# A change to a kernel

A Trainium2 kernel in raw Bass. Each change is traced through the code before it is run; then its result is given, and at the end why.

## The inputs

From the reference program:

~~~python
kernel_name = 'mk_decoder_preln_d1_seqx_r4_8d1f09'
~~~

The reference program's inputs, by name, type and shape:

~~~text
x: float32 [32, 112, 512]
ctx_1024: float32 [32, 375, 256]
mask_BxS2_bf1: bool [32, 375]
L0_attn_Wq: float32 [512, 512]
L0_attn_bq: float32 [512]
L0_attn_Wk: float32 [512, 64]
L0_attn_bk: float32 [64]
L0_attn_Wv: float32 [512, 64]
L0_attn_bv: float32 [64]
L0_attn_Wo: float32 [512, 512]
L0_attn_bo: float32 [512]
L0_xattn_Wq: float32 [512, 2048]
L0_xattn_Wk: float32 [256, 1024]
L0_xattn_Wv: float32 [256, 1024]
L0_xattn_Wo: float32 [2048, 512]
L0_ffn_wg: float32 [512, 8]
L0_ffn_W: float32 [8, 512, 512]
L0_ffn_b: float32 [8, 512]
~~~

## The kernel

This version passes the check below. Parts that the changes do not touch are left out, as marked.

~~~python
from contextlib import ExitStack, contextmanager
import numpy as np
import concourse.bass as bass
from concourse import mybir
F32 = mybir.dt.float32
F32R = mybir.dt.float32r
I32 = mybir.dt.int32
U32 = mybir.dt.uint32
ALU = mybir.AluOpType
ACT = mybir.ActivationFunctionType
AX = mybir.AxisListType
P = 128
HI, LO = 0, 1
PASSES = ((HI, HI), (HI, LO), (LO, HI))
NEG = 1.0e30
class Turn:
    def __init__(self, at, reg=None):
        self.at, self.reg = at, reg
    def count(self, per, more):
        if self.reg is None:
            return self.at * per + more
        return self.reg * per + (self.at * per + more)
    def before(self):
        return Turn(self.at - 1, self.reg)
# ... lines 25 to 32 left out
    def sem(name):
        used.append(nc.alloc_semaphore(name=f"{phase}_{name}"))
        return used[-1]
# ... lines 36 to 38 left out
class Fills:
# ... lines 40 to 46 left out
    def which(self, turn):
        if turn.reg is None and turn.at < 0:
            return "head"
        if turn.reg is None and turn.at == 0:
            return "first"
        if turn.reg is None and turn.at == self.turns:
            return "tail"
        return "last" if turn.reg is None and turn.at == self.turns - 1 else "full"
    def before(self, turn, kinds=None):
        def number(which):
            return sum(kinds is None or f[0] in kinds for f in self.flat(which))
        which = self.which(turn)
# ... lines 59 to 65 left out
    def until(self, turn, fill, kinds=None):
        flat = self.flat(self.which(turn))
        n = flat.index(fill) + 1
        return self.before(turn, kinds) + sum(kinds is None or f[0] in kinds for f in flat[:n])
# ... lines 70 to 76 left out
def window_attention(nc, B, T, x, Wq, bq, Wk, bk, Wv, bv, Wo, bo, x1, h2T, slots, rest):
    C = x.shape[2]
    KC = C // P
    WIN, D = 64, 32
    HEADS = C // D
    R0, R1 = WIN, T - WIN
    QT, KT = WIN // 2 + R1, WIN // 2 + WIN
    TB = 4
    TURNS = B // TB
    SCALE = float(1.0 / np.sqrt(D))
    EPS = 1e-5
# ... lines 88 to 97 stand in the diff
    LAST = [[f for f in fs if f[0] not in "NKQ"] for fs in FULL]
    TAIL = [[("O", 0), ("A", 0), ("M", 0)], [("O", 1), ("M", 1)], [("M", 2)]]
    fills = Fills(HEAD, FIRST, FULL, LAST, TAIL, TURNS, 4)
    AHEAD = [[0, 1], [2], [3], []]
    HALVED = "KQVWANM"
    def back(turn, s, n):
        return (turn, s - n) if s >= n else (turn.before(), s - n + TB)
    with ExitStack() as stack:
        def sb(name, shape, dt=F32):
            return stack.enter_context(nc.sbuf_tensor(f"w_{name}", shape, dt))
        sem = stack.enter_context(semaphores(nc, "w"))
        wq = sb("wq", [P, 2, KC, C], F32R)
        wk = sb("wk", [P, 2, KC, P], F32R)
        wv = sb("wv", [P, 2, KC, P], F32R)
        wo = sb("wo", [P, 2, KC, C], F32R)
        stage = sb("stage", [P, 2, 1024])
        bqs, bks, bvs = sb("bqs", [P, KC]), sb("bks", [P, 1]), sb("bvs", [P, 1])
        bos = sb("bos", [T, C])
        ident = sb("ident", [P, P])
        power = sb("power", [P, 1])
# ... lines 118 to 131 stand in the diff
        top = sb("top", [T, 2, HEADS // 2])
        total = sb("total", [T, 2, HEADS // 2])
        inv = sb("inv", [T, 2, HEADS // 2])
        st1, st2 = sb("st1", [T, 2, 6]), sb("st2", [T, 2, 6])
        R = slots.shape[1]
        blank = sb("blank", [P, 4, R])
# ... lines 138 to 140 left out
        def bank(name):
            return stack.enter_context(nc.psum_tensor(f"w_{name}", [P, 512], F32))
# ... lines 143 to 149 stand in the diff
        xr_in = [sem(f"xr_in{s}") for s in range(TB)]
        blank_made, blank_out = sem("blank_made"), sem("blank_out")
# ... lines 152 to 154 left out
        st2_ready, mv2_ready, rs2_ready, h2_ready = sem("st2"), sem("mv2"), sem("rs2"), sem("h2")
        ve1_ready, ve2_ready, pw1_ready, pw2_ready = sem("ve1"), sem("ve2"), sem("pw1"), sem("pw2")
        scores_ready, top_ready, less_ready, exp_ready = sem("scores"), sem("top"), sem("less"), sem("exp")
        total_ready, inv_ready, normed = sem("total"), sem("inv"), sem("normed")
# ... lines 159 to 164 stand in the diff
            for n in range(2):
                stages.append(([(w[n * half * P:(n + 1) * half * P, :].rearrange("(c p) n -> p c n", p=P), None)],
                               [dst[:, a, n * half:(n + 1) * half, :] for a in (HI, LO)], half))
# ... lines 168 to 176 stand in the diff
            def _(sp):
                def row(turn, s):
# ... lines 179 to 186 left out
                def load_xr(turn, s):
# ... lines 188 to 191 left out
                        sp.wait_ge(x1_out[s], turn.count(16, 0))
                        sp.nop(nofuse=True)
# ... lines 194 to 208 stand in the diff
                for e in range(2):
# ... lines 210 to 215 stand in the diff
                    sp.wait_ge(fill_done, fills.until(at, f))
                    sp.nop(nofuse=True)
                    sp.dma_start(x1[bass.ds(n, 1)].rearrange("a t c -> (a t) c"), xr[:, s, :]).then_inc(x1_out[s], 16)
                def store_h2(turn, s, at, f):
                    t = turn.count(TB * T, (s - 1) * T)
                    t = sp.snap(t) if turn.reg is not None else t
                    sp.wait_ge(fill_done, fills.until(at, f))
# ... lines 223 to 232 left out
                slots_t = slots.rearrange("(n p) r -> p n r", p=P)
                SLOTS = slots_t.shape[1]
                assert 4 * TURNS <= SLOTS < 4 * TURNS + 4
                def clear_slots(turn):
                    n = turn.count(4, 0)
                    n = sp.snap(n) if turn.reg is not None else n
                    sp.dma_start(slots_t[:, bass.ds(n, 4), :], blank[:]).then_inc(blank_out, 16)
                def turn_of(turn, last=False):
                    for s, fs in enumerate(fills.lists[fills.which(turn)]):
# ... lines 242 to 247 left out
                        stores(turn, s, fs)
                sp.wait_ge(blank_made, 2)
# ... lines 250 to 260 stand in the diff
                for s in range(2):
                    sp.wait_ge(h2_out[s], 32 * TURNS)
            B_ALL = 16 * (KC + 5)
            @block.gpsimd
            def _(pool):
                make_identity(pool, ident[:], ident_done)
                pool.wait_ge(power_ready, 1)
                def factors(turn, s, mv, rs, nb, mv_ready, ve_ready, pw_ready, rs_ready):
                    par = s % 2
                    pool.wait_ge(mv_ready, turn.count(TB, s + 1))
                    pool.nop(nofuse=True)
                    pool.tensor_scalar(rs[:, par, :], mv[:, par, 1:2], EPS, None, ALU.add).then_inc(ve_ready, 1)
                    pool.wait_ge(ve_ready, turn.count(TB, s + 1))
                    pool.nop(nofuse=True)
                    pool.tensor_tensor(rs[:, par, :], rs[:, par, :], power[0:T, :], ALU.pow).then_inc(pw_ready, 1)
# ... lines 276 to 283 left out
                def add_bias(turn, s):
                    pool.wait_ge(xr_in[s], turn.count(16, 16))
                    pool.nop(nofuse=True)
                    pool.tensor_tensor(xr[:, s, :], xr[:, s, :], bos[:], ALU.add).then_inc(biased, 1)
                def normalise(turn, s):
# ... lines 289 to 295 stand in the diff
                    first = turn.reg is None and turn.at == 0
                    for s in range(TB):
                        if not last:
                            for n in AHEAD[s]:
                                factors1(Turn(turn.at + 1, turn.reg), n)
                        normalise(turn, s)
                        if not (first and s < 1):
# ... lines 303 to 314 stand in the diff
                          base=B * T, channel_multiplier=1).then_inc(blank_made, 1)
                pool.wait_ge(b_in, B_ALL)
# ... lines 317 to 323 left out
            def places(f, b):
                kind, n = f
                if kind == "K":
                    src = b[:, 0:TB * KT].rearrange("p (b t) -> p b t", b=TB)
                    return [(src[D * j:D * (j + 1), :, 32 * w:32 * w + WIN],
                             *[kd[D * j:D * (j + 1), a, :, w, WIN * j:WIN * (j + 1)] for a in (HI, LO)],
                             bks[D * j:D * (j + 1), :]) for w in range(2) for j in range(4)]
                if kind == "Q":
                    src = b[:, 0:TB * QT].rearrange("p (b t) -> p b t", b=TB)
                    return [(src[:, :, 0:R0], *[qa[:, a, n, :, 0:R0] for a in (HI, LO)], bqs[:, n:n + 1]),
                            (src[:, :, WIN // 2:QT], *[qb[:, a, n, :, R0:T] for a in (HI, LO)], bqs[:, n:n + 1])]
                if kind == "W":
                    src = b[:, 0:TB * WIN].rearrange("p (b t) -> p b t", b=TB)
                    return [(src[WIN * g:WIN * (g + 1), :, D * g:D * (g + 1)],
                             *[vd[WIN * g:WIN * (g + 1), a, :, n, q, WIN * q + D * g:WIN * q + D * (g + 1)]
                               for a in (HI, LO)], None) for q in range(2) for g in range(2)]
                src = b[:, 0:KC * T].rearrange("p (c t) -> p c t", c=KC)
                if kind == "N":
                    return [(src, *[hT[:, a, :, n, :] for a in (HI, LO)], None)]
                if kind == "A":
                    par = (n - 1) % 2
                    return [(src, *[oT[:, par, a] for a in (HI, LO)], None)]
                batch = (n - 3) % TB
                return [(src, *[hs[:, batch // 2, a, :, (batch % 2) * T:(batch % 2 + 1) * T] for a in (HI, LO)], None)]
            @block.scalar
            def _(act):
                def fill(turn, f):
                    b = ps_f[fills.bank(turn, f)]
                    act.wait_ge(fill_ready, fills.until(turn, f))
                    if f[0] == "V":
                        src = b[0:WIN, 0:TB * KT].rearrange("p (b t) -> p b t", b=TB)[:, :, 0:WIN]
                        for e in range(2):
                            last = act.activation(vt[:, 0, :, e, :], src, ACT.Identity, bias=bvs[0:WIN, :])
                        last.then_inc(fill_hi, 1)
# ... lines 358 to 368 stand in the diff
                        act.wait_ge(probsT_ready, turn.count(8, 2 * s + u + 1))
                        act.activation(pT[:, HI, 4 * u:4 * u + 4, :],
                                       ps_t[u][:, 0:4 * T].rearrange("p (c t) -> p c t", c=4), ACT.Copy) \
                            .then_inc(pT_hi, 1)
# ... lines 373 to 385 stand in the diff
                    if at.reg is None and at.at < 0:
                        free = fills.until(at, ("N", s - 2)) if s >= 2 else None
                    elif s >= 2:
                        free = fills.until(at, ("N", s - 2))
                    else:
                        free = fills.until(at.before(), ("N", s + 2))
                    norm(turn, s, xa, rs1, nb1, h1, rs1_ready, free, h1_ready)
                def norm2(turn, s):
                    first = turn.reg is None and turn.at == 0
                    at, step = (turn, s + 1) if s + 1 < TB else (Turn(turn.at + 1, turn.reg), 0)
                    free = None if first and s < 2 else fills.until(at, ("M", step))
                    norm(turn, s, xr, rs2, nb2, h2, rs2_ready, free, h2_ready)
                def step(turn, s, fs, kinds):
                    first = turn.reg is None and turn.at == 0
                    if "T" in kinds and not (first and s < 1):
                        probsT(*back(turn, s, 1))
                    if not (first and s < 3):
# ... lines 403 to 434 stand in the diff
                turn_of(Turn(TURNS - 1))
                for s, fs in enumerate(TAIL):
                    step(Turn(TURNS), s, fs, "T" if s == 0 else "")
# ... lines 438 to 443 stand in the diff
                    dve.nop(nofuse=True)
                    dve.bn_aggr(mv[:, s % 2, :], st[:, s % 2, :]).then_inc(mv_ready, 1)
                def stats1(turn, s):
                    dve.wait_ge(xa_in[s], turn.count(16, 16))
                    if not (turn.reg is None and turn.at == 0 and s < 2):
                        dve.wait_ge(h1_ready, turn.count(TB, s - 1))
# ... lines 450 to 463 stand in the diff
                            last = dve.scalar_tensor_tensor(out=lo, in0=src, scalar=bias, in1=hi.bitcast(F32),
                                                            op0=ALU.add, op1=ALU.subtract)
# ... lines 466 to 473 left out
                def less_top(turn, s):
                    for u in range(2):
                        n = turn.count(8, 2 * s + u + 1)
                        scores = ps_s[u][0:T, :].rearrange("p (h k) -> p h k", k=WIN)
                        dve.wait_ge(scores_ready, n)
                        dve.tensor_reduce(top[:, u, :], scores, AX.X, ALU.max).then_inc(top_ready, 1)
# ... lines 480 to 495 stand in the diff
                    dve.tensor_tensor(xr[:, s, :], ps_f[fills.bank(at, f)][0:T, :], xr[:, s, :], ALU.add) \
                        .then_inc(fill_done, 1)
                    dve.wait_ge(fill_done, fills.until(at, f))
# ... lines 499 to 504 left out
                def step(turn, s, fs, kinds):
                    first = turn.reg is None and turn.at == 0
                    if "T" in kinds and not (first and s < 1):
# ... lines 508 to 518 stand in the diff
                        else:
                            fill(turn, f)
                def turn_of(turn):
                    for s, fs in enumerate(fills.lists[fills.which(turn)]):
                        step(turn, s, fs, "TS")
                for s in range(TB):
# ... lines 525 to 545 stand in the diff
                turn_of(Turn(TURNS - 1))
                for s, fs in enumerate(TAIL):
                    step(Turn(TURNS), s, fs, "T" if s == 0 else "")
            @block.tensor
            def _(pe):
# ... lines 551 to 555 left out
                def fill(turn, f):
                    kind, n = f
                    k = fills.free(turn, f)
                    if not (isinstance(k, int) and k == 0):
                        pe.wait_ge(fill_done, k)
                        if turn.reg is not None and (kind in "KOW" or (kind, n) == ("A", 0)):
                            pe.nop(nofuse=True)
                    out = ps_f[fills.bank(turn, f)]
                    if kind in "NM":
                        at, s = (Turn(turn.at + 1, turn.reg), n) if kind == "N" else back(turn, n, 3)
# ... lines 566 to 572 stand in the diff
                        if kind == "K":
                            pe.wait_ge(fill_done, fills.until(turn, ("N", TB - 1)))
# ... lines 575 to 580 left out
                    elif kind == "W":
                        pe.wait_ge(fill_done, fills.until(turn, ("V", 0)))
# ... lines 583 to 586 left out
                    elif kind == "A":
                        at, s = back(turn, n, 1)
                        pe.wait_ge(pT_lo, at.count(8, 2 * s + 2))
                        if s == 0:
                            pe.wait_ge(fill_done, fills.until(at, ("W", 1)))
# ... lines 592 to 597 left out
                    else:
                        at, s = back(turn, n, 2)
                        a_turn, a_step = (at, s + 1) if s + 1 < TB else (Turn(at.at + 1, at.reg), 0)
                        pe.wait_ge(fill_done, fills.until(a_turn, ("A", a_step)))
# ... lines 602 to 604 left out
                def scores(turn, s):
                    if s == 0:
                        pe.wait_ge(fill_done, fills.until(turn.before(), ("Q", KC - 1)))
                    for u in range(2):
                        if not (turn.reg is None and turn.at == 0 and s == 0):
                            pe.wait_ge(less_ready, turn.count(8, 2 * s + u - 1))
                        for m in range(2 * u, 2 * u + 2):
                            last = product(ps_s[u][0:T, (m % 2) * 4 * WIN:(m % 2 + 1) * 4 * WIN],
                                           [(q[:, a, m, s, :], kd[:, b_, s, w, :])
                                            for w, q in enumerate((qa, qb)) for a, b_ in PASSES])
                        last.then_inc(scores_ready, 1)
                def probsT(turn, s):
                    for u in range(2):
                        pe.wait_ge(normed, turn.count(8, 2 * s + u + 1))
                        if not (turn.reg is None and turn.at == 0 and s == 0):
# ... lines 620 to 626 stand in the diff
                    first = turn.reg is None and turn.at == 0
                    for s, fs in enumerate(fills.lists[fills.which(turn)]):
                        if not (first and s < 1):
                            probsT(*back(turn, s, 1))
                        scores(turn, s)
                        for f in fs:
# ... lines 633 to 642 stand in the diff
                turn_of(Turn(TURNS - 1))
                for s, fs in enumerate(TAIL):
                    if s == 0:
                        probsT(Turn(TURNS - 1), TB - 1)
                    for f in fs:
                        fill(Turn(TURNS), f)
def cross_attention(nc, half, B, T, S, h2T, ctx, mask, Wq, Wk, Wv, Wo, base, result):
    D = 128
    C = h2T.shape[1] * P
    KC = C // P
    CD = ctx.shape[2]
    CC = CD // P
    G = 4
# ... lines 656 to 659 left out
    WIDE = NKC * P
    assert 0 < SE - S or S % 2 == 0
    T2 = 2 * T
    TURNS = B // 2
    SCALE = float(1.0 / np.sqrt(D))
    mdt = mask.dtype
    LATE = [("Q", 0, 3), ("K", 0, 3), ("V", 0, 1), ("V", 0, 2)]
    FULL = [
# ... lines 668 to 676 left out
    HEAD = [f for f in [("C", 0, 0), ("C", 0, 1)] + [("K", 0, g) for g in range(G)] + [("V", 0, c) for c in range(NKC)] +
            [("C", 1, 0), ("C", 1, 1)] + [("Q", 0, g) for g in range(G)] if f not in LATE]
    FIRST = [[f for f in fs if f[0] != "O"] for fs in FULL]
    LAST = [[f for f in fs if f[0] == "O" or f in LATE or (f[0] in "KV" and f[1] == 1)] for fs in FULL]
    TAIL = [("O", 0, 0), ("O", 0, 1)]
# ... lines 682 to 706 left out
        for fs in steps:
# ... lines 708 to 718 left out
    with ExitStack() as stack:
        def sb(name, shape, dt=F32):
            return stack.enter_context(nc.sbuf_tensor(f"x{half}_{name}", shape, dt))
        sem = stack.enter_context(semaphores(nc, f"x{half}"))
        wq = sb("wq", [P, 2, KC, H * D], F32R)
        wk = sb("wk", [P, 2, CC, G * D], F32R)
        wv = sb("wv", [P, 2, CC, G * D], F32R)
        wo = sb("wo", [P, 2, H, C], F32R)
        stage = sb("stage", [P, 4, 512])
# ... lines 728 to 735 left out
        probs = sb("probs", [P, 4, WIDE])
# ... lines 737 to 740 left out
        bias = sb("bias", [T, 4])
        total = sb("total", [T, 4])
        inv = sb("inv", [T, 4])
# ... lines 744 to 750 left out
        w_in = [sem(f"w_in{n}") for n in range(9)]
        w_hi, w_lo = sem("w_hi"), sem("w_lo")
# ... lines 753 to 758 left out
        scores_ready, masked, bias_ready, exp_ready = sem("scores"), sem("masked"), sem("bias_ready"), sem("exp")
        total_ready, inv_ready, normed, probsT_ready = sem("total"), sem("inv_ready"), sem("normed"), sem("probsT")
        pT_hi, pT_lo, pv_ready, o_hi, o_lo = sem("pT_hi"), sem("pT_lo"), sem("pv"), sem("o_hi"), sem("o_lo")
        fill_ready, fill_hi, fill_done = sem("fill_ready"), sem("fill_hi"), sem("fill_done")
# ... lines 763 to 778 left out
        SLOTS = len(slots)
# ... lines 780 to 785 left out
        with nc.Block() as block:
            turns_in_loop = TURNS - 2
            @block.sync
            def _(sp):
# ... lines 790 to 820 left out
                def store(turn, until):
                    for n in range(2):
                        b = row(turn, n)
                        sp.wait_ge(fill_done, until(n))
                        sp.nop(nofuse=True)
                        sp.dma_start(result[b].rearrange("a t c -> (a t) c"), sums[0:T, n, :]).then_inc(stored[n], 16)
                for n, (src, _) in enumerate(stages):
                    if n >= SLOTS:
                        sp.wait_ge(w_lo, n - SLOTS + 1)
                    sp.dma_start(slots[n % SLOTS], src).then_inc(w_in[n % SLOTS], 16)
# ... lines 831 to 848 left out
                sp.wait_ge(w_lo, W_ALL)
# ... lines 850 to 857 left out
            def _(pool):
                make_identity(pool, ident[:], ident_done)
                def heads(turn, s):
# ... lines 861 to 867 left out
                    for h in range(2):
                        n = 2 * s + h
                        m = n % 4
                        pool.wait_ge(inv_ready, turn.count(16, n + 1))
# ... lines 872 to 893 left out
            def _(act):
                def split(n):
                    act.wait_ge(w_in[n % SLOTS], 16 * (n // SLOTS + 1))
                    act.activation(stages[n][1][:, HI], slots[n % SLOTS], ACT.Copy).then_inc(w_hi, 1)
                def fill(turn, f, before, b):
                    act.wait_ge(fill_ready, before + 1)
                    src, dst = source(f, ps_f[b])
                    act.activation(dst[HI], src, ACT.Copy).then_inc(fill_hi, 1)
                def probsT(turn, s):
                    for h in range(2):
# ... lines 904 to 906 left out
                        act.activation(pT[:, s % 2, HI, :, h * T:(h + 1) * T],
                                       ps_t[h][:, 0:NKC * T].rearrange("p (c t) -> p c t", c=NKC),
                                       ACT.Copy).then_inc(pT_hi, 1)
                def out(turn, s):
                    act.wait_ge(pv_ready, turn.count(8, s + 1))
                    g, odd = s % 4, s // 4
                    act.activation(oT[:, HI, 2 * g:2 * g + 2, odd * T:(odd + 1) * T],
                                   ps_o[:, 0:T2].rearrange("p (h t) -> p h t", h=2), ACT.Copy).then_inc(o_hi, 1)
                def exps(turn, s):
                    for h in range(2):
# ... lines 917 to 919 left out
                        act.activation(probs[0:T, m, 0:SE], probs[0:T, m, 0:SE], ACT.Exp, bias=bias[:, m:m + 1], scale=SCALE,
                                       accum_out=total[:, m:m + 1]).then_inc(exp_ready, 1)
                def turn_of(turn):
                    first = turn.reg is None and turn.at == 0
# ... lines 924 to 946 left out
            def _(dve):
# ... lines 948 to 952 left out
                def split(n):
                    dst = stages[n][1]
                    dve.wait_ge(w_hi, n + 1)
                    dve.tensor_tensor(dst[:, LO], slots[n % SLOTS], dst[:, HI].bitcast(F32), ALU.subtract) \
                        .then_inc(w_lo, 1)
                def fill(turn, f, before, b):
                    src, dst = source(f, ps_f[b])
                    dve.wait_ge(fill_hi, halved(turn, f))
                    dve.tensor_tensor(dst[LO], src, dst[HI].bitcast(F32), ALU.subtract).then_inc(fill_done, 1)
                def add(turn, f, before, b):
# ... lines 963 to 965 left out
                    dve.tensor_tensor(sums[0:T, n, :], ps_f[b][0:T, :], sums[0:T, n, :], ALU.add).then_inc(fill_done, 1)
# ... lines 967 to 971 left out
                def maxima(turn, s):
                    for h in range(2):
# ... lines 974 to 979 left out
                        dve.tensor_tensor_reduce(out=probs[0:T, m, 0:SE], in0=ps_s[h][0:T, 0:SE], in1=mrow[:, s // 4, :],
                                                 scale=1.0, scalar=-3.0e38, op0=ALU.add, op1=ALU.max,
                                                 accum_out=top[:, m:m + 1]).then_inc(masked, 1)
                def probsT(turn, s):
                    for h in range(2):
                        dve.wait_ge(pT_hi, turn.count(16, 2 * s + h + 1))
                        dve.tensor_tensor(pT[:, s % 2, LO, :, h * T:(h + 1) * T],
                                          ps_t[h][:, 0:NKC * T].rearrange("p (c t) -> p c t", c=NKC),
                                          pT[:, s % 2, HI, :, h * T:(h + 1) * T].bitcast(F32),
                                          ALU.subtract).then_inc(pT_lo, 1)
# ... lines 990 to 1005 left out
                def turn_of(turn):
                    first = turn.reg is None and turn.at == 0
# ... lines 1008 to 1041 left out
            def _(pe):
# ... lines 1043 to 1090 left out
                def scores(turn, s):
# ... lines 1092 to 1125 left out
                def turn_of(turn):
                    first = turn.reg is None and turn.at == 0
# ... lines 1128 to 1157 left out
def expert_ffn(nc, B, T, x2, wg, W, b, slots, out):
    C = x2.shape[2]
    R = slots.shape[1]
    MEAN, RSTD, GATE, TOKEN = range(C, C + 4)
    KC = C // P
    E = W.shape[0]
    TILES = B * T // P
    SLOTS = TILES + E - 1
    EPS = 1e-5
    BF16 = mybir.dt.bfloat16
    with ExitStack() as stack:
        def sb(name, shape, dt=F32, to=stack):
            return to.enter_context(nc.sbuf_tensor(f"m_{name}", shape, dt))
        sem = stack.enter_context(semaphores(nc, "m"))
# ... lines 1172 to 1174 left out
        with ExitStack() as inner:
# ... lines 1176 to 1218 left out
            TURNS = TILES // 4
# ... lines 1220 to 1233 left out
                    def load_w(turn, o):
                        n = turn.count(1, 0)
                        n = sp.snap(n) if turn.reg is not None else n
                        if turn.at > 0:
                            sp.wait_ge(w_ready, turn.count(KC, o - KC + 1))
                            sp.nop(nofuse=True)
                        sp.dma_start(hn[:, o, :], W[bass.ds(n, 1), o * P:(o + 1) * P, :].rearrange("a p h -> (a p) h")) \
                            .then_inc(w_in[o], 16)
# ... lines 1242 to 1474 left out
        with ExitStack() as inner:
# ... lines 1476 to 1493 left out
            TURNS, REST = SLOTS // U, SLOTS % U
# ... lines 1495 to 1585 left out
                    def transpose(turn, k):
                        pe.wait_ge(h_ready, turn.count(U, k + 1))
                        if not is_first(turn, k, 2):
                            pe.wait_ge(rT_lo, turn.count(U, k - 1))
                        for c in range(KC):
                            last = pe.transpose(ps_t[k % 2][:, c * P:(c + 1) * P], h[:, k % 2, c * P:(c + 1) * P], ident[:])
                        last.then_inc(rT_ready, 1)
# ... lines 1593 to 1609 left out
def decoder_block(nc, x, ctx_1024, mask, attn_Wq, attn_bq, attn_Wk, attn_bk, attn_Wv, attn_bv, attn_Wo, attn_bo,
                  xattn_Wq, xattn_Wk, xattn_Wv, xattn_Wo, ffn_wg, ffn_W, ffn_b, out):
    B, T, C = x.shape
    S = ctx_1024.shape[1]
    E = ffn_W.shape[0]
    N = B * T
    rows = (N // P + E - 1) * P
    R = C + 4
# ... lines 1618 to 1626 left out
    for half, (base, result) in enumerate(((x1, x1_half), (x1_half, x2))):
# ... lines 1628 to 1633 left out
def kernel(**inputs):
# ... lines 1635 to 1650 left out
    B, T, C = inputs['x'].shape
    return got[0][:B * T].reshape(B, T, C)
~~~

## The check

Each version is built for the chip and then run in the instruction-level simulator with its race detector on. The run must end, and the outputs must be finite and agree with the reference within bounds. A version can fail by a data race, a semaphore race, a deadlock, NaN or inf, wrong values, a read of memory that it has not written, or a refusal by the build. The simulator fills memory that was never written with NaN and refuses most reads of bytes that still belong to an earlier tile. The race detector takes semaphore waits and drains, with what follows from them, as order. Queue order serves between TensorE's matmuls and transposes, except in the row-tile case below; on another engine it does not order a compute instruction's write after an earlier compute instruction's read, whatever the distance. It also counts as data races, when nothing orders them, two engines on one PSUM bank and 32-partition quadrant, reads included; two matmuls from different row tiles of one tiling mode into one bank and quadrant; and two Pool instructions in which different Q7 cores both read or both write the same 16 partitions, the cores being counted from each operand's start partition. A wait on an engine's compute instruction covers its earlier compute instructions. Most reads of SBUF or PSUM bytes last written under another tensor's name are refused, padding included.

## Change 1, to the kernel above

~~~diff
--- before.py
+++ after.py
@@ -88,10 +88,10 @@
     KQ = [("K", 0)] + [("Q", m) for m in range(KC)]
     HEAD = [[("N", s) for s in range(TB)] + KQ]
     FULL = [
-        [("V", 0), ("O", 0), ("A", 0), ("W", 0), ("W", 1), ("M", 0), ("N", 0)],
-        [("O", 1), ("A", 1), ("M", 1), ("N", 1)],
-        [("O", 2), ("A", 2), ("M", 2), ("N", 2)],
-        [("N", 3), ("O", 3), KQ[0], ("A", 3)] + KQ[1:] + [("M", 3)],
+        [("V", 0), ("O", 0), ("A", 0), ("W", 0), ("W", 1), ("M", 0)],
+        [("O", 1), ("N", 0), ("A", 1), ("M", 1), ("N", 1)],
+        [("O", 2), ("N", 2), ("A", 2), ("M", 2), ("N", 3)],
+        [("O", 3), KQ[0], ("A", 3)] + KQ[1:] + [("M", 3)],
     ]
     FIRST = [[f for f in fs if not (f[0] == "A" and s < 1 or f[0] == "O" and s < 2 or f[0] == "M" and s < 3)]
              for s, fs in enumerate(FULL)]
@@ -118,14 +118,14 @@
         xa = sb("xa", [T, TB, C])
         xr = sb("xr", [T, TB, C])
         h1 = sb("h1", [T, 2, C])
-        h2 = sb("h2", [T, 2, C])
+        h2 = sb("h2", [P, 2, C])
         hT = sb("hT", [P, 2, KC, TB, T], F32R)
         qa = sb("qa", [P, 2, KC, TB, T], F32R)
         qb = sb("qb", [P, 2, KC, TB, T], F32R)
         kd = sb("kd", [P, 2, TB, 2, 4 * WIN], F32R)
         vt = sb("vt", [WIN, 2, TB, 2, WIN])
         vd = sb("vd", [P, 2, TB, 2, 2, P], F32R)
-        probs = sb("probs", [T, 2, HEADS // 2, WIN])
+        probs = sb("probs", [P, 2, HEADS // 2, WIN])
         pT = sb("pT", [P, 2, HEADS // 2, T], F32R)
         oT = sb("oT", [P, 2, 2, KC, T], F32R)
         hs = sb("hs", [P, 2, 2, KC, 2 * T], F32R)
@@ -143,7 +143,7 @@
         ps_s = [bank(f"ps_s{u}") for u in range(2)]
         ps_t = [bank(f"ps_t{u}") for u in range(2)]
         ps_f = [bank(f"ps_f{n}") for n in range(4)]
-        w_in = [sem(f"w_in{n}") for n in range(2)]
+        w_in = [sem(f"w_in{n}") for n in range(4)]
         w_hi, w_lo, b_in = sem("w_hi"), sem("w_lo"), sem("b_in")
         ident_done, power_ready, zeroed = sem("ident"), sem("power"), sem("zeroed")
         xa_in = [sem(f"xa_in{s}") for s in range(TB)]
@@ -159,6 +159,7 @@
         probsT_ready, pT_hi, pT_lo = sem("probsT"), sem("pT_hi"), sem("pT_lo")
         biased = sem("biased")
         fill_ready, fill_hi, fill_done = sem("fill_ready"), sem("fill_hi"), sem("fill_done")
+        k_half = sem("k_half")
         half = KC // 2
         stages = []
         for w, dst in ((Wq, wq), (Wo, wo)):
@@ -168,9 +169,13 @@
         kv = 2 * D
         kv_src = [(w.rearrange("(c p) n -> p c n", p=P), (j, e)) for j, w in enumerate((Wk, Wv)) for e in range(2)]
         N_KV = 2
+        rooms = [stage[:, 0, :], stage[:, 1, :], h2[:].rearrange("t n c -> t (n c)"),
+                 probs[:].rearrange("t u h k -> t (u h k)")]
+        ROOMS = len(rooms)
         def staged(n, c):
-            return stage[:, n % 2, :].rearrange("p (c n) -> p c n", c=c)
+            return rooms[n % ROOMS].rearrange("p (c n) -> p c n", c=c)
         plan = [stages[0], stages[1], "kv", stages[2], stages[3]]
+        KQ_PLAN = 3
         with nc.Block() as block:
             loop = TURNS - 2
             @block.sync
@@ -194,15 +199,15 @@
                     sp.dma_start(xr[:, s, :], x[bass.ds(n, 1)].rearrange("a t c -> (a t) c")).then_inc(xr_in[s], 16)
                 for s in range(TB):
                     load_xa(Turn(0), s, None)
-                for n, what in enumerate(plan):
-                    if n >= 2:
-                        sp.wait_ge(w_lo, n - 1)
+                def load_w(n, what):
                     if what == "kv":
                         for src, (j, e) in kv_src:
                             at = staged(n, 2 * KC)[:, j * KC:(j + 1) * KC, e * kv:(e + 1) * kv]
-                            sp.dma_start(at, src).then_inc(w_in[n % 2], 16)
+                            sp.dma_start(at, src).then_inc(w_in[n % ROOMS], 16)
                     else:
-                        sp.dma_start(staged(n, half), what[0][0][0]).then_inc(w_in[n % 2], 16)
+                        sp.dma_start(staged(n, half), what[0][0][0]).then_inc(w_in[n % ROOMS], 16)
+                for n, what in enumerate(plan[:ROOMS]):
+                    load_w(n, what)
                 for c in range(KC):
                     sp.dma_start(bqs[:, c:c + 1], bq[c * P:(c + 1) * P].rearrange("(p a) -> p a", a=1)) \
                         .then_inc(b_in, 16)
@@ -210,6 +215,9 @@
                     sp.dma_start(bks[e * kv:(e + 1) * kv, :], bk.rearrange("(p a) -> p a", a=1)).then_inc(b_in, 16)
                     sp.dma_start(bvs[e * kv:(e + 1) * kv, :], bv.rearrange("(p a) -> p a", a=1)).then_inc(b_in, 16)
                 sp.dma_start(bos[:], bo.rearrange("(a n) -> a n", a=1).to_broadcast([T, C])).then_inc(b_in, 16)
+                for n, what in enumerate(plan[ROOMS:], ROOMS):
+                    sp.wait_ge(w_lo, n - ROOMS + 1)
+                    load_w(n, what)
                 def store_x1(turn, s, at, f):
                     n = turn.count(TB, s)
                     n = sp.snap(n) if turn.reg is not None else n
@@ -250,11 +258,11 @@
                 turn_of(Turn(0))
                 with sp.Fori(0, loop) as j:
                     turn_of(Turn(1, j))
+                sp.dma_start(slots_t[:, 4 * TURNS:SLOTS, :], blank[:, 0:SLOTS - 4 * TURNS, :]).then_inc(blank_out, 16)
+                sp.dma_start(rest.rearrange("(n p) c -> p n c", p=P), blank[:, :, 0:C]).then_inc(blank_out, 16)
                 turn_of(Turn(TURNS - 1), last=True)
                 for s, fs in enumerate(TAIL):
                     stores(Turn(TURNS), s, fs)
-                sp.dma_start(slots_t[:, 4 * TURNS:SLOTS, :], blank[:, 0:SLOTS - 4 * TURNS, :]).then_inc(blank_out, 16)
-                sp.dma_start(rest.rearrange("(n p) c -> p n c", p=P), blank[:, :, 0:C]).then_inc(blank_out, 16)
                 sp.wait_ge(blank_out, 16 * (TURNS + 2))
                 for s in range(TB):
                     sp.wait_ge(x1_out[s], 16 * TURNS)
@@ -289,7 +297,7 @@
                     for u in range(2):
                         pool.wait_ge(inv_ready, turn.count(8, 2 * s + u + 1))
                         pool.nop(nofuse=True)
-                        pool.tensor_tensor(probs[:, u], probs[:, u],
+                        pool.tensor_tensor(probs[0:T, u], probs[0:T, u],
                                            inv[:, u, :].unsqueeze(2).to_broadcast([T, HEADS // 2, WIN]),
                                            ALU.mult).then_inc(normed, 1)
                 def turn_of(turn, last=False):
@@ -303,12 +311,12 @@
                             add_bias(*back(turn, s, 1))
                         if not (first and s < 2):
                             factors2(*back(turn, s, 2))
+                for a in (HI, LO):
+                    pool.memset(kd[:, a].bitcast(F32), 0.0).then_inc(zeroed, 1)
                 for s in range(TB):
                     factors1(Turn(0), s)
-                for tile in (kd, vd):
-                    for a in (HI, LO):
-                        last = pool.memset(tile[:, a].bitcast(F32), 0.0)
-                last.then_inc(zeroed, 1)
+                for a in (HI, LO):
+                    pool.memset(vd[:, a].bitcast(F32), 0.0).then_inc(zeroed, 1)
                 pool.memset(blank[:], 0.0).then_inc(blank_made, 1)
                 pool.wait_ge(blank_made, 1)
                 pool.iota(blank[:, :, R - 1:R].rearrange("p n a -> p (n a)").bitcast(I32), pattern=[[P, 4]],
@@ -358,11 +366,13 @@
                         return
                     if f[0] == "M" and f[1] % 2 and not (turn.reg is None and turn.at == 0):
                         act.wait_ge(h2_out[((f[1] - 3) % TB) // 2], turn.count(32, 0) if f[1] == 3 else turn.count(32, -32))
-                    for src, hi, lo, bias in places(f, b):
+                    for n, (src, hi, lo, bias) in enumerate(places(f, b)):
                         if bias is None:
                             last = act.activation(hi, src, ACT.Copy)
                         else:
                             last = act.activation(hi, src, ACT.Identity, bias=bias)
+                        if f[0] == "K" and n == 3:
+                            last.then_inc(k_half, 1)
                     last.then_inc(fill_hi, 1)
                 def probsT(turn, s):
                     for u in range(2):
@@ -373,13 +383,13 @@
                 def exps(turn, s):
                     for u in range(2):
                         act.wait_ge(less_ready, turn.count(8, 2 * s + u + 1))
-                        act.activation(probs[:, u], probs[:, u], ACT.Exp, scale=SCALE).then_inc(exp_ready, 1)
+                        act.activation(probs[0:T, u], probs[0:T, u], ACT.Exp, scale=SCALE).then_inc(exp_ready, 1)
                 def norm(turn, s, xin, rs, nb, h, rs_ready, free, done):
                     par = s % 2
                     act.wait_ge(rs_ready, turn.count(TB, s + 1))
                     if free is not None:
                         act.wait_ge(fill_ready, free)
-                    act.activation(h[:, par, :], xin[:, s, :], ACT.Identity, bias=nb[:, par, :], scale=rs[:, par, :]) \
+                    act.activation(h[0:T, par, :], xin[:, s, :], ACT.Identity, bias=nb[:, par, :], scale=rs[:, par, :]) \
                         .then_inc(done, 1)
                 def norm1(turn, s):
                     at = turn.before()
@@ -403,32 +413,41 @@
                         norm2(*back(turn, s, 3))
                     if "S" in kinds:
                         exps(turn, s)
-                    if "N" in [f[0] for f in fs]:
-                        for n in AHEAD[s]:
+                    ahead = AHEAD[s] if fills.which(turn) in ("first", "full") else []
+                    if ("A", s) not in fs:
+                        for n in ahead:
                             norm1(Turn(turn.at + 1, turn.reg), n)
                     for f in fs:
+                        if f[0] == "A":
+                            for n in ahead:
+                                norm1(Turn(turn.at + 1, turn.reg), n)
                         if f[0] in HALVED:
                             fill(turn, f)
                 def turn_of(turn):
                     for s, fs in enumerate(fills.lists[fills.which(turn)]):
                         step(turn, s, fs, "TS")
+                def split(n, what):
+                    arrivals = sum(len(kv_src) if plan[m] == "kv" else 1 for m in range(n % ROOMS, n + 1, ROOMS))
+                    act.wait_ge(w_in[n % ROOMS], 16 * arrivals)
+                    if what == "kv":
+                        act.activation(wk[:, HI], staged(n, 2 * KC)[:, 0:KC], ACT.Copy)
+                        act.activation(wv[:, HI], staged(n, 2 * KC)[:, KC:2 * KC], ACT.Copy).then_inc(w_hi, 1)
+                    else:
+                        act.activation(what[1][HI], staged(n, half), ACT.Copy).then_inc(w_hi, 1)
                 norm1(Turn(0), 0)
                 norm1(Turn(0), 1)
                 for n in range(TB):
                     fill(Turn(-1), ("N", n))
                     if n + 2 < TB:
                         norm1(Turn(0), n + 2)
-                for n, what in enumerate(plan):
-                    act.wait_ge(w_in[n % 2], {0: 16, 1: 16, 2: 16 + 16 * len(kv_src), 3: 32, 4: 32 + 16 * len(kv_src)}[n])
-                    if what == "kv":
-                        act.activation(wk[:, HI], staged(n, 2 * KC)[:, 0:KC], ACT.Copy)
-                        act.activation(wv[:, HI], staged(n, 2 * KC)[:, KC:2 * KC], ACT.Copy).then_inc(w_hi, 1)
-                    else:
-                        act.activation(what[1][HI], staged(n, half), ACT.Copy).then_inc(w_hi, 1)
+                for n in range(KQ_PLAN):
+                    split(n, plan[n])
                 act.wait_ge(b_in, B_ALL)
-                act.wait_ge(zeroed, 2)
+                act.wait_ge(zeroed, 5)
                 for f in KQ:
                     fill(Turn(-1), f)
+                for n in range(KQ_PLAN, len(plan)):
+                    split(n, plan[n])
                 turn_of(Turn(0))
                 with act.Fori(0, loop) as j:
                     turn_of(Turn(1, j))
@@ -438,6 +457,19 @@
             @block.vector
             def _(dve):
                 dve.memset(power[:], -0.5).then_inc(power_ready, 1)
+                for a in (HI, LO):
+                    dve.memset(qa[:, a, :, :, R0:T].bitcast(F32), 0.0)
+                    last = dve.memset(qb[:, a, :, :, 0:R0].bitcast(F32), 0.0)
+                last.then_inc(zeroed, 1)
+                def split(n, what):
+                    dve.wait_ge(w_hi, n + 1)
+                    if what == "kv":
+                        dve.tensor_tensor(wk[:, LO], staged(n, 2 * KC)[:, 0:KC], wk[:, HI].bitcast(F32), ALU.subtract)
+                        dve.tensor_tensor(wv[:, LO], staged(n, 2 * KC)[:, KC:2 * KC], wv[:, HI].bitcast(F32),
+                                          ALU.subtract).then_inc(w_lo, 1)
+                    else:
+                        dve.tensor_tensor(what[1][LO], staged(n, half), what[1][HI].bitcast(F32), ALU.subtract) \
+                            .then_inc(w_lo, 1)
                 def stats(turn, s, xin, st, mv, st_ready, mv_ready):
                     dve.bn_stats(st[:, s % 2, :], xin[:, s, :]).then_inc(st_ready, 1)
                     dve.wait_ge(st_ready, turn.count(TB, s + 1))
@@ -450,14 +482,19 @@
                     stats(turn, s, xa, st1, mv1, st1_ready, mv1_ready)
                 def fill(turn, f):
                     b = ps_f[fills.bank(turn, f)]
-                    dve.wait_ge(fill_hi, fills.until(turn, f, HALVED))
+                    if f[0] == "K":
+                        dve.wait_ge(k_half, turn.count(1, 2))
+                    else:
+                        dve.wait_ge(fill_hi, fills.until(turn, f, HALVED))
                     if f[0] == "V":
                         src = b[0:WIN, 0:TB * KT].rearrange("p (b t) -> p b t", b=TB)[:, :, WIN // 2:WIN // 2 + WIN]
                         for e in range(2):
                             last = dve.tensor_scalar(vt[:, 1, :, e, :], src, bvs[0:WIN, :], None, ALU.add)
                         last.then_inc(fill_done, 1)
                         return
-                    for src, hi, lo, bias in places(f, b):
+                    for n, (src, hi, lo, bias) in enumerate(places(f, b)):
+                        if f[0] == "K" and n == 4:
+                            dve.wait_ge(fill_hi, fills.until(turn, f, HALVED))
                         if bias is None:
                             last = dve.tensor_tensor(lo, src, hi.bitcast(F32), ALU.subtract)
                         else:
@@ -480,16 +517,15 @@
                         dve.wait_ge(top_ready, n)
                         if not (turn.reg is None and turn.at == 0 and s == 0):
                             dve.wait_ge(probsT_ready, turn.count(8, 2 * s + u - 1))
-                        dve.tensor_tensor(probs[:, u], scores,
+                        dve.tensor_tensor(probs[0:T, u], scores,
                                           top[:, u, :].unsqueeze(2).to_broadcast([T, HEADS // 2, WIN]),
                                           ALU.subtract).then_inc(less_ready, 1)
-                def totals(turn, s):
-                    for u in range(2):
-                        n = turn.count(8, 2 * s + u + 1)
-                        dve.wait_ge(exp_ready, n)
-                        dve.tensor_reduce(total[:, u, :], probs[:, u], AX.X, ALU.add).then_inc(total_ready, 1)
-                        dve.wait_ge(total_ready, n)
-                        dve.reciprocal(inv[:, u, :], total[:, u, :]).then_inc(inv_ready, 1)
+                def totals(turn, s, u):
+                    n = turn.count(8, 2 * s + u + 1)
+                    dve.wait_ge(exp_ready, n)
+                    dve.tensor_reduce(total[:, u, :], probs[0:T, u], AX.X, ALU.add).then_inc(total_ready, 1)
+                    dve.wait_ge(total_ready, n)
+                    dve.reciprocal(inv[:, u, :], total[:, u, :]).then_inc(inv_ready, 1)
                 def residual(at, f, turn, s):
                     dve.wait_ge(fill_ready, fills.until(at, f))
                     dve.wait_ge(biased, turn.count(TB, s + 1))
@@ -508,11 +544,12 @@
                         probsT(*back(turn, s, 1))
                     if "S" in kinds:
                         less_top(turn, s)
-                    if "N" in [f[0] for f in fs]:
+                        totals(turn, s, 0)
+                    if fills.which(turn) in ("first", "full"):
                         for n in AHEAD[s]:
                             stats1(Turn(turn.at + 1, turn.reg), n)
                     if "S" in kinds:
-                        totals(turn, s)
+                        totals(turn, s, 1)
                     for f in fs:
                         if f[0] == "O":
                             residual(turn, f, *back(turn, s, 2))
@@ -525,21 +562,12 @@
                     stats1(Turn(0), s)
                 for n in range(TB):
                     fill(Turn(-1), ("N", n))
-                for a in (HI, LO):
-                    dve.memset(qa[:, a, :, :, R0:T].bitcast(F32), 0.0)
-                    last = dve.memset(qb[:, a, :, :, 0:R0].bitcast(F32), 0.0)
-                last.then_inc(zeroed, 1)
-                for n, what in enumerate(plan):
-                    dve.wait_ge(w_hi, n + 1)
-                    if what == "kv":
-                        dve.tensor_tensor(wk[:, LO], staged(n, 2 * KC)[:, 0:KC], wk[:, HI].bitcast(F32), ALU.subtract)
-                        dve.tensor_tensor(wv[:, LO], staged(n, 2 * KC)[:, KC:2 * KC], wv[:, HI].bitcast(F32),
-                                          ALU.subtract).then_inc(w_lo, 1)
-                    else:
-                        dve.tensor_tensor(what[1][LO], staged(n, half), what[1][HI].bitcast(F32), ALU.subtract) \
-                            .then_inc(w_lo, 1)
+                for n in range(KQ_PLAN):
+                    split(n, plan[n])
                 for f in KQ:
                     fill(Turn(-1), f)
+                for n in range(KQ_PLAN, len(plan)):
+                    split(n, plan[n])
                 turn_of(Turn(0))
                 with dve.Fori(0, loop) as j:
                     turn_of(Turn(1, j))
@@ -566,7 +594,7 @@
                         h, ready = (h1, h1_ready) if kind == "N" else (h2, h2_ready)
                         pe.wait_ge(ready, at.count(TB, s + 1))
                         for c in range(KC):
-                            last = pe.transpose(out[:, c * T:(c + 1) * T], h[:, s % 2, c * P:(c + 1) * P],
+                            last = pe.transpose(out[:, c * T:(c + 1) * T], h[0:T, s % 2, c * P:(c + 1) * P],
                                                 ident[0:T, 0:T])
                     elif kind in "KV":
                         w = wk if kind == "K" else wv
@@ -620,7 +648,7 @@
                             pe.wait_ge(pT_lo, turn.count(8, 2 * s + u - 1))
                         for c in range(4):
                             last = pe.transpose(ps_t[u][:, c * T:(c + 1) * T],
-                                                probs[:, u, 2 * c:2 * c + 2, :].rearrange("p h k -> p (h k)"),
+                                                probs[0:T, u, 2 * c:2 * c + 2, :].rearrange("p h k -> p (h k)"),
                                                 ident[0:T, 0:T])
                         last.then_inc(probsT_ready, 1)
                 def turn_of(turn):
@@ -633,10 +661,11 @@
                             fill(turn, f)
                 for s in range(TB):
                     fill(Turn(-1), ("N", s))
-                pe.wait_ge(zeroed, 2)
-                pe.wait_ge(w_lo, len(plan))
+                pe.wait_ge(zeroed, 5)
+                pe.wait_ge(w_lo, KQ_PLAN)
                 for f in KQ:
                     fill(Turn(-1), f)
+                pe.wait_ge(w_lo, len(plan))
                 turn_of(Turn(0))
                 with pe.Fori(0, loop) as j:
                     turn_of(Turn(1, j))
~~~

### Trace

1. The diff, hunk by hunk.
 - FULL: N fills move to ("N",0),("N",1) in step 1, ("N",2),("N",3) in step 2, none in step 3. AHEAD stays [[0,1],[2],[3],[]].
 - h2 and probs go from T rows to P rows; uses take [0:T].
 - w_in: 2 to 4 semaphores. New semaphore k_half.
 - rooms: two halves of stage, h2, probs as staging for weights; KQ_PLAN = 3.
 - SP: four plan items load at once, the fifth after the biases with a w_lo wait. The blank stores move before the last turn.
 - Pool: kd memsets come first, each incrementing zeroed, then factors1, then vd.
 - ACT: k_half after place 3 of K; norm1 placed before the A fill; splits in two groups; zeroed waits for 5.
 - DVE: qa/qb memsets first; K waits k_half; totals split by u; stats1 gating.
 - PE: zeroed 5, w_lo 3, then w_lo 5 after KQ.

2. Staging sizes. stage is [P,2,1024], so a room holds 1024 floats. `h2[:].rearrange("t n c -> t (n c)")` holds 2C; `staged(n, half)` needs half*C. With KC = C/128 and HEADS = C/32, probs holds HEADS/2*64 = C. half*C = 1024 at C = 512 (half = 2); h2 gives 1024; probs gives 2*8*64 = 1024, since its dim 1 is 2. KC*T in one bank of 512 fits T = 128 at most; T = R1+WIN. kv needs 2*KC*128 = 1024. All four agree at C = 512.

3. Does the fifth item reuse room 0 safely? n = 4: `sp.wait_ge(w_lo, n - ROOMS + 1)` is w_lo >= 1, the DVE split of item 0, which follows w_hi 1, so both reads are done. Arrivals: kv is item 2, room 2 (h2), 4 DMAs; `range(n % ROOMS, n+1, ROOMS)` gives for n = 4 items 0 and 4: 32. For n = 2: 64. Each in-flight count is a full total, and item 4 starts only after item 0 landed. That closes the shared-semaphore concern.

4. Do h2 and probs get overwritten while staged weights are still read? Item 2 (kv, h2) and item 3 (probs) are read by ACT split, then DVE split. First probs write: less_top(Turn 0, step 0) on DVE, which follows DVE's split of item 3 in program order; between DVE's own read and its write, queue order does not order a write after an earlier read. The waits between must cover it. less_top waits `scores_ready`, 1. PE's scores come after `pe.wait_ge(w_lo, len(plan))`, w_lo 5, incremented by DVE's split of item 4, whose wait covers the earlier ones. So the DVE write follows scores_ready, follows w_lo 5. ACT's read of probs at split 3 increments w_hi, on which DVE split waits. Ordered.
 First h2 write: ACT norm2 for batch 0 in step 3, `rs2_ready` wait; rs2 depends on residual, which depends on PE fill O after w_lo 5. Ordered. The transpose reads h2[0:T] after norm2.

5. Name rule: staging is written by DMA under w_h2 and w_probs through the tensor's own view, and read through the same tensor. kv's four DMAs write [P,KC,kv] blocks, e in 0..1, j in 0..1: with kv = 64 they cover 2*KC*128. Read covers all. Closed.

6. N order and h1 parity. h1 has two slots; norm1(n) frees at N(n-2). New lists in order: step 1: O1, N0, A1, M1, N1; step 2: O2, N2, A2, M2, N3. norm1 s = 0,1 issued in ACT step 0 (AHEAD[0] = [0,1]) at ("A",0) in fs for full, or at the head for first. norm1 for 2 in step 1 before A1: free is `fills.until(at, ("N", s-2))` with at = turn.before() of turn+1, i.e. N0 in the same turn; PE's N0 precedes A1. In ACT step 1, fs is O1, N0, A1: ACT handles N0's fill, then norm1(2) waiting fill_ready for N0. Fine. norm1(3), step 2 before A2, needs N1 at step 1's end. Fine. norm1(0) for the next turn at step 0 uses `fills.until(at.before(), ("N", s+2))`: N2 of the previous turn's list, already done; in turn 0, at = Turn(0), at.before() = Turn(-1) with N2 in HEAD. Fine. N2 in step 2 comes before A2 and needs norm1(2) from step 1: done. N3 needs norm1(3), issued before A2: fine. In "first", A0 is absent, ACT uses the head path. A1 in first: dropped only if s < 1, so kept.

7. Does ACT before A0 stall? norm1(0,1) wait rs1_ready from Pool factors1, which needs mv1 from DVE stats1 in step 0, after less_top and totals u=0. Stats1 (turn+1, 0) waits h1_ready count(TB, s-1): for s = 0, turn t+1: 4(t+1)-1, i.e. norm1 of s = 2 of turn t done: previous turn. s = 1: 4(t+1), h1 of s = 3: done. s = 2: 4(t+1)+1: needs norm1(0), issued by ACT in step 0. DVE in step 1 waits on it; ACT norm1(0) needs the Pool only. Pool step s: factors1 for AHEAD[s], then normalise. ACT step 0: probsT, norm2, exps, then V0 and A0 order: fs V0, O0, A0, so ACT fills V0 first, then norm1, then A0. The V0 fill needs PE V0, after scores. PE's next-step probsT waits normed from Pool, which waits inv, from DVE totals(u=1), before which stats1 runs without waiting on the current step's ACT norm1. Pool waits on factors1 before normalise: needs mv1 only. No cycle.
 At s = 3 of stats1 in step 2: h1_ready 4(t+1)+2, norm1(1), done in step 0. Fine.

8. xa reuse. load_xa is issued by SP at points on left-out lines (stores/turn_of), with a wait probably on h1_ready. Norm1 moved later than before within the step; the left-out loads' waits decide, and the loads of turn+1 keep the same order by semaphores. load_xa's third argument is not visible in turn_of. Step 3 has fs without N; a left-out condition there is not judged.

9. FIRST/LAST/TAIL. LAST strips N, K, Q; step conditions formerly `"N" in fs` would be wrong for step 0, hence `fills.which(turn) in ("first","full")`. Turn(TURNS-1) is "last", Turn(TURNS) is "tail": no stats. Pool has its `last` flag and the counts agree. In the loop Turn(1, j) is "full".

10. K reads hT for all batches: `fills.until(turn, ("N", TB-1))` is N3 of step 2, before K. hT WAR: N0 of turn t writes hT while V0 of the same turn reads hT of this turn. V0 is in step 0 on PE; N0's hT writes by ACT follow fill_ready N0, which PE sets after V0 in PE order. ps_f banks rotate by 4 per fill and free is computed from the lists; the number of fills per turn is 23 or so in both versions, with the total unchanged: V, W2, N4, O4, A4, M4, K, Q4 = 24 with KC = 4, divisible by 4, so the bank in the loop is fixed.
 The first list: O drops 2, A 1, M 3, giving 18; the bank arithmetic is in the left-out lines and the dropped members are as before.

11. hs/oT/vd hazards from order: M, A and O keep their relative order in each step. Q of the next turn is after A3, as before. vd: W0, W1 remain after A0, and A0 reads vd of the previous turn, unchanged.

12. kd halves: ACT's K places 0..3 then k_half, `turn.count(1, 2)`: Turn(-1) gives 1, Turn(0) gives 2. K is filled once per turn in HEAD, first and full, so the sum matches. DVE places 0-3 write kd LO reading hi of w = 0 while ACT works on w = 1: both read ps_f's bank in the same 32-partition quadrants. ACT reads b[32j.., ] for places 4-7 and DVE reads b for places 0-3. Does anything order ACT's place 4 (quadrant 0) against DVE's place 0 (quadrant 0)? k_half is incremented by place 3; ACT runs on to place 4, quadrant 0, while DVE starts place 0, quadrant 0, of the same bank. places builds `for w in range(2) for j in range(4)`, so place 4 is w=1, j=0: `src[0:32]` of the same bank. DVE's place 0 waits only k_half; ACT's place 4 waits for nothing. The two are unordered, on one bank and quadrant, reads included. The Trainium skill's PSUM page says two engines reading one bank × quadrant raise PSUM_COLLISION, ScalarE-read with VectorE-read included. DVE waits fill_hi only at n == 4, too late for places 0-3. The fault is present in the HEAD K already.

13. Remaining places. zeroed: DVE 1 + Pool 2 + 2 = 5; both waits are at 5, the full total. Blank DMAs moved earlier: blank is not rewritten by SP; blank_out total unchanged. totals(u) order: totals u=0 before stats1 waits exp_ready 1, from ACT exps after less_ready; ACT issues exps before the fills. Fine. LO split of qa zero regions: memset precedes K/Q fills, zeroed 5 covers. Pool kd memsets precede factors1 without dependence.

14. Forecast: the unordered PSUM reads of the K bank by ACT (places 4-7) and DVE (places 0-3) stand on every run, in the same quadrants. No deadlock, staging fault or count error was found that would come first.

Verdict before the run: it fails with a data race (chance of passing: 5 in 100).

### Result

The version failed with a data race.

~~~text
PsumBankConflict: PSUM bank conflict (core 0): DVE READ(w_ps_f0) and the earlier Activation READ(w_ps_f0) both use PSUM bank 4, partitions 0-31, and nothing orders them: the earlier instruction is Activation instruction #17 and engine DVE is only synchronized with Activation instructions through #16.
Prior Instruction I-747 : ACT Activation out=[dt.float32r@w_kd_set+256:[[4096, 32], [512, 4], [1, 64]]] in=[dt.float32@w_ps_f0_set+32:[[512, 32], [96, 4], [1, 64]], dt.float32@w_bks_set:[[1, 32], [1, 1]], 1, 0] func=ActivationFunctionType.Identity 
Current Instruction I-1218 : DVE TensorScalarPtr wait:S[w_k_half]>=1 out=[dt.float32r@w_kd_set+2048:[[4096, 32], [512, 4], [1, 64]]] in=[dt.float32@w_ps_f0_set:[[512, 32], [96, 4], [1, 64]], dt.float32@w_bks_set:[[1, 32], [1, 1]], dt.float32@w_kd_set:[[4096, 32], [512, 4], [1, 64]]] op0=AluOpType.add reverse0=False op1=AluOpType.subtract reverse1=False apply_transpose=False is_tensor_scalar_addr=False is_scalar_tensor_tensor=True is_tensor_tensor_scan=False negate_second_output=False 
~~~

## Trying a fix

Step 12 found it: Activation #17 (I-747, `w_ps_f0_set+32`) is K place 4, and DVE I-1218 is place 0, released by `w_k_half>=1`, which covers only #16. Both read bank 4, partitions 0-31. Making `j` the outer index of K's places gives each half its own quadrants.

~~~diff
--- before.py
+++ after.py
@@ -336,5 +336,5 @@
                     return [(src[D * j:D * (j + 1), :, 32 * w:32 * w + WIN],
                              *[kd[D * j:D * (j + 1), a, :, w, WIN * j:WIN * (j + 1)] for a in (HI, LO)],
-                             bks[D * j:D * (j + 1), :]) for w in range(2) for j in range(4)]
+                             bks[D * j:D * (j + 1), :]) for j in range(4) for w in range(2)]
                 if kind == "Q":
                     src = b[:, 0:TB * QT].rearrange("p (b t) -> p b t", b=TB)
~~~

Places 0-3 now cover partitions 0-63 and places 4-7 cover 64-127. After `k_half` ACT touches only the upper quadrants, while DVE stays in the lower ones until its `fill_hi` wait at place 4. Sources, destinations and counts stay the same, and the early start is kept. The remaining risk is a second fault hidden so far, above all in the left-out SP loads that follow the moved N fills. Chance of passing: 84 in 100.

The patched version passed the check.

The pass confirms that K's two halves now use separate quadrants; the patched version was not run on a chip. It cures the fault by a new order of the places without adding a wait, keeps `k_half` and DVE's early start, and gives up only the old order of places, `w` before `j`. The forecast's risk in the SP loads was a guess at left-out lines; no fault showed there. The change's other hunks were not tested singly.

## Why change 1 failed

The rule comes from the check as stated: two engines on one PSUM bank and 32-partition quadrant with nothing ordering them, reads included, count as a conflict. Before the change, DVE waited on `fill_hi` before its first K place, and ACT increments that only at its last.

The fault can show on a chip too (not run). The Trainium skill's PSUM page says ScalarE and VectorE reads overlapping on one bank and quadrant raise `PSUM_COLLISION`, mostly returning wrong data; different columns do not help.

The trace in hindsight. The forecast was right, by the right cause. Step 12 decided it.

Step 2 has "probs holds HEADS/2*64 = C"; the tile holds 2*(HEADS/2)*64 = 2C = 1024 floats, the figure its next sentence uses. Step 10 has "23 or so"; the full list has 1+2+4+4+4+4+1+4 = 24, as it then counts. Its "rotate by 4 per fill" is wrong too if it means a step of 4: with four `ps_f` banks that would never change the bank. Step 7 says "ACT norm1(0) needs the Pool only"; `norm` also waits on `fill_ready` for N2 of the previous turn's list, as step 6 has it. That fill is earlier, so no cycle follows.

Step 8 (`load_xa`) and the bank arithmetic of step 10 rested on left-out lines. The patched version keeps the reordered fills, the staging in `h2` and `probs` and the earlier blank stores, so those doubts close for the simulator. The trace named no second fault, and none showed.

To carry over. When a change lets a second engine start on part of a PSUM tile before the first engine has finished its list of places, check whether any remaining place shares a bank and 32-partition quadrant with a place that the second engine may already reach, with nothing ordering the two; disjoint columns and read-only access do not make it safe.
